# A change to a kernel

A Trainium2 kernel in raw Bass. Each change is traced through the code before it is run; then its result is given, and at the end why.

## The inputs

From the reference program:

~~~python
kernel_name = 'mk_seq_postln_d1_jaxref_r4_6c9aba'
~~~

The reference program's inputs, by name, type and shape:

~~~text
L0_attn_x: float32 [1, 4096, 256]
L0_attn_Wq: float32 [256, 256]
L0_attn_bq: float32 [256]
L0_attn_Wk: float32 [256, 64]
L0_attn_bk: float32 [64]
L0_attn_Wv: float32 [256, 64]
L0_attn_bv: float32 [64]
L0_attn_Wo: float32 [256, 256]
L0_attn_bo: float32 [256]
L0_ffn_W_r: float32 [256, 256]
L0_ffn_W_k: float32 [256, 256]
L0_ffn_W_v: float32 [256, 256]
L0_ffn_mu_r: float32 [256]
L0_ffn_mu_k: float32 [256]
~~~

## The kernel

This version passes the check below. Parts that the changes do not touch are left out, as marked.

~~~python
from contextlib import ExitStack
import concourse.bass as bass
from concourse import mybir
F32 = mybir.dt.float32
BF16 = mybir.dt.bfloat16
ALU = mybir.AluOpType
ACT = mybir.ActivationFunctionType
AX_X = mybir.AxisListType.X
P = 128
HEADS = 16
GROUPS = 4
HPG = HEADS // GROUPS
WINDOW = 128
BLK = 128
SUB = 32
NSUB = BLK // SUB
TILE_KEYS = WINDOW + SUB
SB_BLKS = 4
SB = SB_BLKS * BLK
NTILE = GROUPS * NSUB
TPB = 3
NMAXB = -(-NTILE // TPB)
NSCORE = 2 * GROUPS
# ... lines 24 to 26 left out
K_PART = (0, 0, 0, 1, 1, 2)
NREP = sum(Q_RUNS)
# ... lines 29 to 33 left out
def attention_channel_mix(nc, x_nat, x_feat, w_first, w_rest, out):
    S, D = out.shape[1], out.shape[2]
    DH = D // HEADS
    DKV = GROUPS * DH
    DC = D // P
    NBLK = S // BLK
    NSB = S // SB
    QCH = D // P
    NCH = QCH + 1
    ROWS = NREP * DH
    SCALE = float(DH) ** -0.5
    assert 2 * DKV == P and ROWS == 96 and NBLK % SB_BLKS == 0 and NSB % 2 == 0
    N_COLS = NCH + 2 * DC
    MU_COL = NCH
    assert QCH * 2 == HPG and GROUPS * SUB == BLK
    out_blk = out.rearrange("b (t p) d -> (b t) p d", p=BLK)
    q_dram = nc.dram_tensor("q_parts", [2, SB_BLKS, QCH, PARTS, P, BLK], BF16, kind="Internal").ap()
    k_dram = nc.dram_tensor("k_parts", [PARTS, DKV, S], BF16, kind="Internal").ap()
    SPILLS = 16 * PARTS * QCH
    K_STACKS = 16 * NREP
    Q_STACKS = 16 * len(Q_RUNS)
    WINDOW_OPS = 4
    MAX_IN = 16 * MPARTS
    with ExitStack() as ctx:
# ... lines 58 to 61 left out
        def sem(name):
            return ctx.enter_context(nc.semaphore(name))
        ident = sb("ident", [P, P])
        ident_b = sb("ident_b", [P, P], BF16)
        edge_f = sb("edge_f", [P, 2, SUB])
        first_f = sb("first_f", [P, NSUB, TILE_KEYS])
        first_mask = sb("first_mask", [P, NSUB, TILE_KEYS], BF16)
        first = sb("first", [P, N_COLS + DC * NCH * P])
        small_cols = first[:, 0:N_COLS]
        wqkv = first[:, N_COLS:].rearrange("p (c n) -> p c n", c=DC)
        rest_w = sb("rest_w", [P, D + DC * D + 3 * DC * D])
        bo_b = rest_w[:, 0:D]
        wo = rest_w[:, D:D + DC * D].rearrange("p (c n) -> p c n", c=DC)
        w_t = rest_w[:, D + DC * D:].rearrange("p (w c n) -> p w c n", w=3, c=DC)
# ... lines 76 to 78 left out
        x_in = sb("x_in", [P, 2, SB_BLKS, D])
        x_bo = sb("x_bo", [P, X_BO, D])
        x_t = sb("x_t", [P, 2, DC, SB])
        kv_proj = sb("kv_proj", [P, SB])
        rest = sb("rest", [P, NCH, SB])
        parts = sb("parts", [P, NCH, PARTS, SB], BF16)
        qs = sb("qs", [P, 2, SB_BLKS, HPG, GROUPS, BLK], BF16)
        ks = sb("ks", [P, 2, GROUPS, WINDOW + SB], BF16)
        vals = sb("vals", [P, 2, SB_BLKS, GROUPS, VCOL])
        q_tiles = sb("q_tiles", [P, 2, NTILE, HPG * SUB], BF16)
        windows = sb("windows", [P, 2, GROUPS, NSUB, TILE_KEYS], BF16)
        neg_max = sb("neg_max", [P, NTILE])
        max_parts = sb("max_parts", [P, NTILE, MPARTS], BF16)
        max_rows = sb("max_rows", [P, 2, SUB], BF16)
# ... lines 93 to 125 left out
        s_const = sem("s_const")
        s_masks = sem("s_masks")
        s_zero = sem("s_zero")
        s_idle = sem("s_idle")
        s_first = sem("s_first")
        s_restw = sem("s_restw")
        s_x = [sem("s_x0"), sem("s_x1")]
        s_xbo = sem("s_xbo")
        s_xt = [sem("s_xt0"), sem("s_xt1")]
        s_proj = sem("s_proj")
        s_pcp = sem("s_pcp")
        s_vtr = sem("s_vtr")
        s_val = sem("s_val")
        s_hi = sem("s_hi")
        s_rest = sem("s_rest")
        s_mid = sem("s_mid")
        s_lo = sem("s_lo")
        s_spill_k = sem("s_spill_k")
        s_spill_q = sem("s_spill_q")
        s_stack = sem("s_stack")
        s_stack0 = sem("s_stack0")
        s_tiles = sem("s_tiles")
        h_x = sem("h_x")
        h_proj = sem("h_proj")
        h_hi = sem("h_hi")
        h_pcp = sem("h_pcp")
        h_rest = sem("h_rest")
        h_mid = sem("h_mid")
        h_lo = sem("h_lo")
        h_spill_k = sem("h_spill_k")
        h_spill_q = sem("h_spill_q")
        h_stack_k = sem("h_stack_k")
        h_stack_q = sem("h_stack_q")
# ... lines 159 to 164 stand in the diff
        s_maxrow = sem("s_maxrow")
        s_maxin = sem("s_maxin")
        s_score = sem("s_score")
        s_exp = sem("s_exp")
        s_prob = sem("s_prob")
        s_av = sem("s_av")
        s_att_t = sem("s_att_t")
        s_atr = sem("s_atr")
        s_recip = sem("s_recip")
        s_att = sem("s_att")
        s_ctr = sem("s_ctr")
        s_att_c = sem("s_att_c")
        s_wo_ps = sem("s_wo_ps")
        s_y1 = sem("s_y1")
        s_ln1 = sem("s_ln1")
        s_rstd1 = sem("s_rstd1")
        s_shift1 = sem("s_shift1")
        s_x2 = sem("s_x2")
        s_x2tr = sem("s_x2tr")
        s_x2t = sem("s_x2t")
        s_x2p = sem("s_x2p")
        s_diff = sem("s_diff")
        s_mix = sem("s_mix")
        s_r = sem("s_r")
        s_k = sem("s_k")
        s_tanh = sem("s_tanh")
        s_relu = sem("s_relu")
        s_act_k = sem("s_act_k")
        s_v = sem("s_v")
        s_gated = sem("s_gated")
        s_y2 = sem("s_y2")
        s_ln2 = sem("s_ln2")
        s_rstd2 = sem("s_rstd2")
        s_shift2 = sem("s_shift2")
        s_out = sem("s_out")
        s_store = [sem("s_store0"), sem("s_store1")]
        def later(t, n):
            return not isinstance(t, int) or t >= n
        def at(j, par, d):
            return (j + d) % SB_BLKS, par ^ ((j + d) // SB_BLKS & 1)
# ... lines 205 to 210 stand in the diff
            return s * 8 + 16 - 8 * par
        def scored(t, i):
            if isinstance(t, int) and t == 0:
                return i // 2 + 1
            return t * NSCORE - NSCORE // 2 + i + 1
        def max_bank(t, j, i):
            if j in THREE_BANKS and later(t, 2):
                return (max_ps[0], max_ps[1], proj_ps)[i % 3]
            return max_ps[i % 2]
        LAST = NBLK - 1
        FIN = NBLK - 4
        def value_bank(u):
            return proj_ps if u == LAST else av_ps
        def r_bank(u):
            return max_ps[1] if u >= FIN else gen0
        def k_bank(u):
            return max_ps[0] if u >= FIN else gen0
        block = ctx.enter_context(nc.Block())
        def run(eng, start, step, finish):
            def superblock(s, par, left=2):
                for j in range(SB_BLKS if left else SB_BLKS - 1):
                    step(s, j, par, project=left > 0, coming=left > 1, maxima=left > 0 or j < SB_BLKS - 1,
                         scores=True)
            start()
            superblock(0, 0)
            for s in range(1, NSB - 3):
                superblock(s, s % 2)
            for left in (2, 1, 0):
                superblock(NSB - 1 - left, (NSB - 1 - left) % 2, left)
            finish()
        def behind(t, j, scores, n):
            return later(t, n) and (scores or j - n < SB_BLKS)
        @block.sync
        def _(sp):
            def load_x(s, par):
                if later(s, 2):
                    sp.wait_ge(s_proj, (s - 1) * NCH)
                    sp.nop(nofuse=True)
                sp.dma_start(x_t[:, par, :, cols(s)], x_feat[s][:, :, cols(s)]).then_inc(s_xt[par], 16)
            def load_rows(s, par):
                if later(s, 2):
                    sp.wait_ge(s_xbo, (s - 1) * SB_BLKS)
                    sp.nop(nofuse=True)
                sp.dma_start(x_in[:, par], x_nat[s]).then_inc(s_x[par], 16)
            def spill_q(s, par, m):
                sp.wait_ge(s_lo, s * NCH + m + 2)
                sp.nop(nofuse=True)
                j0 = 1 if s == 0 else 0
                for a in range(PARTS):
                    sp.dma_start(q_dram[par, j0:, m, a].rearrange("j p t -> p j t"),
                                 parts[:, 1 + m, a, j0 * BLK:].rearrange("p (j t) -> p j t", t=BLK)).then_inc(s_spill_q, 16)
            def spill_k(s):
                sp.wait_ge(s_lo, s * NCH + 1)
                sp.nop(nofuse=True)
                c = cols(s)
                sp.dma_start(k_dram[:, :, bass.ds(s * SB + c.start, SB - c.start)].rearrange("a p t -> p a t"),
                             parts[0:DKV, 0, :, c]).then_inc(s_spill_k, 16)
            def stack_k(s, par):
                sp.wait_ge(s_spill_k, s * 16 + 16)
                if later(s, 2):
                    sp.wait_ge(s_score, scored(s * SB_BLKS - SB_BLKS - 1, NSCORE - 1))
                sp.nop(nofuse=True)
                for r in range(NREP):
                    src = k_dram[K_PART[r]].rearrange("(g d) t -> d g t", d=DH)
                    if not later(s, 1):
                        sp.dma_start(ks[r * DH:(r + 1) * DH, par, :, WINDOW + BLK:], src[:, :, BLK:SB]).then_inc(s_stack_k, 16)
                    else:
                        sp.dma_start(ks[r * DH:(r + 1) * DH, par],
                                     src[:, :, bass.ds(s * SB - WINDOW, WINDOW + SB)]).then_inc(s_stack_k, 16)
            def stack_q(s, par, blocks, done):
                sp.wait_ge(s_spill_q, s * SPILLS + SPILLS)
                if later(s, 2):
                    sp.wait_ge(s_score, scored(s * SB_BLKS - SB_BLKS - 1, NSCORE - 1))
                for i, n in enumerate(Q_RUNS):
                    row = sum(Q_RUNS[:i]) * DH
                    sp.dma_start(qs[row:row + n * DH, par, blocks].rearrange("r j (m x) g t -> r (j m) (x g t)", m=QCH),
                                 q_dram[par, blocks, :, 0:n].rearrange("j m a (d y) t -> (a d) (j m) (y t)", d=DH)
                                 ).then_inc(done, 16)
            def head_spill_k():
                sp.wait_ge(h_lo, 1)
                sp.nop(nofuse=True)
                sp.dma_start(k_dram[:, :, head].rearrange("a p t -> p a t"), parts[0:DKV, 0, :, head]).then_inc(h_spill_k, 16)
            def head_spill_q(m):
                sp.wait_ge(h_lo, m + 2)
                sp.nop(nofuse=True)
                sp.dma_start(q_dram[0, 0, m].rearrange("a p t -> p a t"), parts[:, 1 + m, :, head]).then_inc(h_spill_q, 16)
            def head_stack_k():
                sp.wait_ge(h_spill_k, 16)
                sp.nop(nofuse=True)
                for r in range(NREP):
                    sp.dma_start(ks[r * DH:(r + 1) * DH, 0, :, WINDOW:WINDOW + BLK],
                                 k_dram[K_PART[r], :, head].rearrange("(g d) t -> d g t", d=DH)).then_inc(h_stack_k, 16)
            def max_in(t, j, par):
                sp.wait_ge(s_maxrow, t + 1)
                sp.nop(nofuse=True)
                for a in range(MPARTS):
                    sp.dma_start(qs[ROWS + a:ROWS + a + 1, par, j].rearrange("a h g t -> a (h g t)"),
                                 max_rows[a::MPARTS, j % 2]).then_inc(s_maxin, 16)
            def store(t, buf):
                sp.wait_ge(s_out, t + 1)
                sp.nop(nofuse=True)
                sp.dma_start(out_blk[t], out_t[:, buf]).then_inc(s_store[buf], 16)
            def load_head():
                sp.dma_start(x_t[:, 0, :, head], x_feat[0][:, :, head]).then_inc(h_x, 16)
# ... lines 315 to 328 stand in the diff
            def step(s, j, par, project, coming, maxima, scores):
# ... lines 330 to 340 stand in the diff
                if project and j == 2:
                    stack_q(s + 1, 1 - par, slice(1, SB_BLKS), s_stack)
                if project and j == 1:
                    stack_q(s + 1, 1 - par, slice(0, 1), s_stack0)
                if coming and j == 3:
                    load_rows(s + 2, par)
# ... lines 347 to 352 stand in the diff
                for u in range(LAST - 5, NBLK):
                    store(u, u % 2)
                for buf in range(2):
                    sp.wait_ge(s_store[buf], 16 * (NBLK // 2) + 1)
                    sp.nop(nofuse=True)
            run(sp, start, step, finish)
        @block.gpsimd
        def _(pool):
            def x_plus_bo(u):
                s, par, j = u // SB_BLKS, u // SB_BLKS % 2, u % SB_BLKS
                if u >= X_BO:
                    pool.wait_ge(s_y1, u - X_BO + 1)
                if u == 0:
                    pool.wait_ge(s_restw, 16)
                if j == 0:
                    pool.wait_ge(s_x[par], loaded(s, par))
                nc.gpsimd.tensor_tensor(x_bo[:, u % X_BO], x_in[:, par, j], bo_b, ALU.add).then_inc(s_xbo, 1)
            def low_part(s, m):
                pool.wait_ge(s_mid, s * NCH + m + 1)
                c = cols(s)
                nc.gpsimd.tensor_tensor(parts[:, m, 2, c], rest[:, m, c], parts[:, m, 1, c], ALU.subtract).then_inc(s_lo, 1)
            def head_low(m):
                pool.wait_ge(h_mid, m + 1)
                nc.gpsimd.tensor_tensor(parts[:, m, 2, head], rest[:, m, head], parts[:, m, 1, head], ALU.subtract).then_inc(h_lo, 1)
            def mask(t, i, buf):
                pool.wait_ge(s_exp, scored(t, i))
                pool.nop(nofuse=True)
                v = probs[:, buf, i].rearrange("p (h q) -> p h q", q=BLK)
# ... lines 381 to 391 left out
                rstd(u, var1, mv1, rstd1, shift1, s_ln1, s_rstd1, s_shift1)
            def second_rstd(u):
                b = u % 2
                rstd(u, var2[b], mv2[b], rstd2[b], shift2[b], s_ln2, s_rstd2, s_shift2)
            def difference(u):
                pool.wait_ge(s_x2t, u + 1)
                if u:
                    pool.wait_ge(s_mix, u * 4)
                if u and u % SB_BLKS == 0:
                    pool.wait_ge(s_x2p, u // SB_BLKS)
                k0 = u % SB_BLKS * BLK
                nc.gpsimd.tensor_tensor(diff[:, :, :], x2_t[:, :, k0 + 1:k0 + 1 + BLK], x2_t[:, :, k0:k0 + BLK],
                                        ALU.subtract).then_inc(s_diff, 1)
            def constants():
                nc.gpsimd.memset(minus_half[:, :], -0.5).then_inc(s_const, 1)
                nc.gpsimd.memset(ident[:, :], 0.0).then_inc(s_const, 1)
                nc.gpsimd.memset(edge_f[:, :, :], 0.0).then_inc(s_const, 1)
                pool.wait_ge(s_const, 3)
                nc.gpsimd.affine_select(out=ident[:, :], in_=ident[:, :], compare_op=ALU.not_equal, fill=1.0, base=0,
                                        pattern=[[-1, P]], channel_multiplier=1).then_inc(s_ident, 1)
                pool.wait_ge(s_ident, 1)
                nc.gpsimd.affine_select(out=edge_f[ROWS:P, 0], in_=edge_f[ROWS:P, 0], compare_op=ALU.is_gt, fill=MASKED,
                                        base=0, pattern=[[1, SUB]], channel_multiplier=-1).then_inc(s_const, 1)
                nc.gpsimd.affine_select(out=edge_f[ROWS:P, 1], in_=edge_f[ROWS:P, 1], compare_op=ALU.is_ge, fill=MASKED,
                                        base=0, pattern=[[-1, SUB]], channel_multiplier=1).then_inc(s_const, 1)
                pool.wait_ge(s_const, 5)
                nc.gpsimd.memset(first_f[:, :, :], 0.0).then_inc(s_const, 1)
                pool.wait_ge(s_const, 6)
# ... lines 420 to 436 stand in the diff
                low_part(1, 1)
                low_part(1, 2)
            def step(s, j, par, project, coming, maxima, scores):
                t = s * SB_BLKS + j
                ahead = project and later(s, 1)
                f2, f3, f4 = (behind(t, j, scores, n) for n in (2, 3, 4))
                if ahead and j == 0:
                    low_part(s + 1, 1)
                if f3:
                    difference(t - 3)
                if scores:
                    mask(t, 1, j % 2)
                if scores and t:
                    mask(t, 2, j % 2)
                if f2:
                    first_rstd(t - 2)
                if scores and t:
                    mask(t, 0, j % 2)
                if f2 and t < NBLK:
                    x_plus_bo(t)
                if scores:
                    mask(t, 5, j % 2)
                if scores and t:
                    mask(t, 4, j % 2)
                if scores:
                    mask(t, 3, j % 2)
                if coming and j == 3:
                    low_part(s + 2, 0)
# ... lines 465 to 496 left out
        def _(act):
            def high_part(s, m, ps=None):
                act.wait_ge(s_proj, s * NCH + m + 1)
                if later(s, 1):
# ... lines 501 to 511 left out
                if m == 0:
                    if later(s, 1):
                        act.wait_ge(s_vtr, s)
                    nc.scalar.activation(kv_proj[:, c], (ps or proj_ps)[:, c], ACT.Identity,
                                         bias=small_cols[:, 0:1]).then_inc(s_pcp, 1)
            def middle_part(s, m):
                act.wait_ge(s_rest, s * NCH + m + 1)
                c = cols(s)
                nc.scalar.copy(parts[:, m, 1, c], rest[:, m, c]).then_inc(s_mid, 1)
            def head_high(m):
                if m == 0:
                    act.wait_ge(s_first, 16)
                act.wait_ge(h_proj, m + 1)
                nc.scalar.activation(parts[:, m, 0, head], head_bank(m)[:, head], ACT.Identity,
                                     bias=small_cols[:, m:m + 1]).then_inc(h_hi, 1)
                if m == 0:
                    nc.scalar.activation(kv_proj[:, head], head_bank(m)[:, head], ACT.Identity,
                                         bias=small_cols[:, 0:1]).then_inc(h_pcp, 1)
            def head_middle(m):
                act.wait_ge(h_rest, m + 1)
                nc.scalar.copy(parts[:, m, 1, head], rest[:, m, head]).then_inc(h_mid, 1)
            def exps(t, i, buf):
                act.wait_ge(s_score, scored(t, i))
                if i <= 1 and later(t, 2):
                    act.wait_ge(s_av, t - 1)
                nc.scalar.activation(probs[:, buf, i], score_ps[i % 2][:, :], ACT.Exp, scale=SCALE).then_inc(s_exp, 1)
            def window_copy(t, s, j, par, half):
                if half == 0:
                    if t == 0:
                        act.wait_ge(s_zero, 1)
                        act.wait_ge(h_stack_k, K_STACKS)
                    elif t == 1 or j == 0:
                        act.wait_ge(s_stack_k, s * K_STACKS + K_STACKS)
# ... lines 545 to 555 stand in the diff
            def att_c_copy(u):
                act.wait_ge(s_ctr, u + 1)
                nc.scalar.copy(att_c[:, :, :],
                               value_bank(u)[:, 0:D].rearrange("p (c q) -> p c q", q=BLK)).then_inc(s_att_c, 1)
            def first_norm(u):
                act.wait_ge(s_shift1, u + 1)
                if u >= 3:
                    act.wait_ge(s_x2tr, u - 2)
                    act.wait_ge(s_y2, u - 2)
                nc.scalar.activation(x2[:, u % 3], y1[:, :], ACT.Identity, bias=shift1[:, 0:1],
                                     scale=rstd1[:, 0:1]).then_inc(s_x2, 1)
            def x2_t_copy(u):
                act.wait_ge(s_x2tr, u + 1)
                if u >= SB_BLKS:
                    act.wait_ge(s_mix, (u - 2) * 4)
                k0 = 1 + u % SB_BLKS * BLK
                nc.scalar.copy(x2_t[:, :, k0:k0 + BLK],
                               gen1[:, 0:DC * BLK].rearrange("p (c q) -> p c q", q=BLK)).then_inc(s_x2t, 1)
            def tanh(u):
                act.wait_ge(s_r, u + 1)
                if u >= FIN:
                    act.wait_ge(s_gated, u)
                nc.scalar.activation(tanh_r[:, :], r_bank(u)[:, 0:D], ACT.Tanh, scale=0.5).then_inc(s_tanh, 1)
            def relu(u):
                act.wait_ge(s_k, u + 1)
                nc.scalar.activation(relu_k[:, :, :], k_bank(u)[:, 0:DC * BLK].rearrange("p (c q) -> p c q", q=BLK),
                                     ACT.Relu).then_inc(s_relu, 1)
            def square(u):
                act.wait_ge(s_relu, u + 1)
                nc.scalar.activation(act_k[:, :, :], relu_k[:, :, :], ACT.Square).then_inc(s_act_k, 1)
            def second_norm(u):
                act.wait_ge(s_shift2, u + 1)
                if u >= 2:
                    act.wait_ge(s_store[u % 2], 16 * (u // 2) + 1)
                nc.scalar.activation(out_t[:, u % 2], y2[u % 2][:, :], ACT.Identity, bias=shift2[u % 2][:, 0:1],
                                     scale=rstd2[u % 2][:, 0:1]).then_inc(s_out, 1)
            def head_stack_q():
                act.wait_ge(h_spill_q, 16 * QCH)
                for i, n in enumerate(Q_RUNS):
                    row = sum(Q_RUNS[:i]) * DH
# ... lines 596 to 607 stand in the diff
                loads()
                head_high(0)
                head_high(1)
                head_middle(0)
                head_high(2)
# ... lines 613 to 634 stand in the diff
                middle_part(1, 2)
            def step(s, j, par, project, coming, maxima, scores):
                t = s * SB_BLKS + j
                ahead = project and later(s, 1)
                f1, f2, f3, f5 = (behind(t, j, scores, n) for n in (1, 2, 3, 5))
                more = maxima and (project or j < SB_BLKS - 2)
                s2 = s if j < SB_BLKS - 2 else s + 1
                j2, p2 = at(j, par, 2)
                if ahead and j == 0:
                    middle_part(s + 1, 1)
                if more:
                    window_copy(t + 2, s2, j2, p2, 0)
                if coming and j == 3:
                    high_part(s + 2, 0)
                if scores and t:
                    exps(t, 0, j % 2)
                if scores:
                    exps(t, 1, j % 2)
                if scores and t:
                    exps(t, 2, j % 2)
                if scores:
                    exps(t, 3, j % 2)
                if more:
                    window_copy(t + 2, s2, j2, p2, 1)
                    window_copy(t + 2, s2, j2, p2, 2)
                if f1:
                    att_t_copy(t - 1)
                if f2:
                    first_norm(t - 2)
# ... lines 664 to 671 left out
                if more:
                    window_copy(t + 2, s2, j2, p2, 3)
# ... lines 674 to 731 left out
        def _(dve):
            def rest_part(s, m, ps=None):
                dve.wait_ge(s_hi, s * NCH + m + 1)
                if m == 0:
                    dve.wait_ge(s_pcp, s + 1)
                if later(s, 1):
                    dve.wait_ge(s_lo, s * NCH - NCH + m + 1)
# ... lines 739 to 749 left out
            def val_copy(s, par):
                dve.wait_ge(s_vtr, s + 1)
                if later(s, 2):
                    dve.wait_ge(s_av, s * SB_BLKS - 3)
                nc.vector.tensor_copy(vals[:, par, :, :, 0:DH],
                                      proj_ps[:, 0:SB].rearrange("p (j x g d) -> p j x g d", x=2, g=GROUPS, d=DH)[:, :, 1]
                                      ).then_inc(s_val, 1)
            def tile_q(t, s, j, par):
                if t == 0:
                    dve.wait_ge(h_stack_q, Q_STACKS)
                elif j == (1 if s == 0 else 0):
                    dve.wait_ge(s_stack0, s * Q_STACKS + Q_STACKS)
                elif j == (2 if s == 0 else 1):
                    dve.wait_ge(s_stack, s * Q_STACKS + Q_STACKS)
                nc.vector.tensor_copy(q_tiles[0:ROWS, j % 2].rearrange("r n (h q) -> r n h q", q=SUB),
                                      qs[0:ROWS, par, j].rearrange("r h g (n q) -> r (g n) h q", q=SUB)
                                      ).then_inc(s_tiles, 1)
            def tile_max(t, j, i):
                n = min(TPB, NTILE - TPB * i)
                dve.wait_ge(s_maxsc, t * NMAXB + i + 1)
                nc.vector.tensor_reduce(neg_max[:, TPB * i:TPB * i + n],
                                        max_bank(t, j, i)[:, 0:n * TILE_KEYS].rearrange("p (n k) -> p n k", k=TILE_KEYS),
                                        AX_X, ALU.max, negate=True).then_inc(s_max, 1)
            def turn_max(t, j):
# ... lines 774 to 778 left out
                if later(t, 2):
# ... lines 780 to 816 left out
            def normalise(u):
# ... lines 818 to 824 left out
                nc.vector.tensor_tensor(att[:, :].rearrange("p (g h v) -> p h g v", g=GROUPS, v=DH),
                                        acc[:, :, :, 0:DH], rc.to_broadcast([P, HPG, GROUPS, DH]),
                                        ALU.mult).then_inc(s_att, 1)
            def first_residual(u):
                dve.wait_ge(s_wo_ps, u + 1)
                dve.wait_ge(s_xbo, u + 1)
                if u:
                    dve.wait_ge(s_x2, u)
                nc.vector.tensor_tensor(y1[:, :], gen1[:, 0:D], x_bo[:, u % X_BO],
                                        ALU.add).then_inc(s_y1, 1)
                moments(u, y1, s_y1, stats1, mv1, var1, s_ln1)
            def constants():
                nc.vector.memset(idle_rows[:, :], 0.0).then_inc(s_idle, 1)
                nc.vector.memset(windows[ROWS:P].rearrange("r b g n k -> r (b g n) k")[:, :, SUB:WINDOW], 0.0).then_inc(s_masks, 1)
                nc.vector.memset(ks[0:ROWS, 0, :, 0:WINDOW], 0.0).then_inc(s_zero, 1)
                dve.wait_ge(s_ident, 1)
                nc.vector.tensor_copy(ident_b[:, :], ident[:, :]).then_inc(s_masks, 1)
                dve.wait_ge(s_const, 5)
                dve.wait_ge(s_masks, 2)
                for buf in range(2):
                    nc.vector.tensor_copy(q_tiles[ROWS:P, buf].rearrange("r n (h q) -> r (n h) q", q=SUB),
                                          ident_b[ROWS:P, ROWS:P].unsqueeze(1).to_broadcast([SUB, NTILE * HPG, SUB])
                                          ).then_inc(s_masks, 1)
                    for e, k0 in enumerate((0, WINDOW)):
                        nc.vector.tensor_copy(windows[ROWS:P, buf, :, :, k0:k0 + SUB].rearrange("r g n k -> r (g n) k"),
                                              edge_f[ROWS:P, e].unsqueeze(1).to_broadcast([SUB, NTILE, SUB])
                                              ).then_inc(s_masks, 1)
            def fills():
                nc.vector.memset(vals[:, :, :, :, DH:DH + 1], 1.0).then_inc(s_zero, 1)
                nc.vector.memset(vals[:, :, :, :, DH + 1:], 0.0).then_inc(s_zero, 1)
                nc.vector.memset(x2_t[:, :, 0:1], 0.0).then_inc(s_zero, 1)
                for buf in range(2):
                    nc.vector.memset(out_t[:, buf, 0:1], 0.0).then_inc(s_store[buf], 1)
# ... lines 858 to 877 stand in the diff
                tile_max(0, 0, 2)
                tile_max(0, 0, 3)
# ... lines 880 to 888 stand in the diff
                t = s * SB_BLKS + j
                ahead = project and later(s, 1)
                f1, f2, f3, f4 = (behind(t, j, scores, n) for n in (1, 2, 3, 4))
                jn = (j + 1) % SB_BLKS
                if maxima:
                    tile_max(t + 1, jn, 0)
                    tile_max(t + 1, jn, 1)
                    tile_max(t + 1, jn, 2)
                if f3:
                    token_before(t - 3)
                if maxima:
                    tile_max(t + 1, jn, 3)
                if f2:
                    first_residual(t - 2)
                if f4:
                    gate(t - 4)
                if f3:
                    mixed(t - 3, 0)
                if coming and j == 3:
                    rest_part(s + 2, 0)
                if maxima:
                    tile_max(t + 1, jn, 4)
                    tile_max(t + 1, jn, 5)
                if f3:
                    mixed(t - 3, 1)
                if maxima:
                    turn_max(t + 1, j + 1)
                if maxima and (project or j < SB_BLKS - 2):
                    tile_q(t + 2, s if j < SB_BLKS - 2 else s + 1, *at(j, par, 2))
# ... lines 918 to 954 left out
        def _(pe):
            def head_chunk(m):
# ... lines 957 to 959 left out
                for c in range(DC):
                    ins = nc.tensor.matmul(head_bank(m)[:, head], wqkv[:, c, m * P:(m + 1) * P], x_t[:, 0, c, head],
                                           start=(c == 0), stop=(c == DC - 1))
                ins.then_inc(h_proj, 1)
            def project_chunk(s, m, par, ps=None):
                if m == 0:
                    pe.wait_ge(s_xt[par], loaded(s, par))
                    if later(s, 2):
                        pe.wait_ge(s_val, s)
                    if later(s, 2):
                        pe.wait_ge(s_max, (s - 1) * SB_BLKS * NMAXB)
                elif ps is None:
                    pe.wait_ge(s_rest, s * NCH + m)
                    if m == 1:
                        pe.wait_ge(s_pcp, s + 1)
                    if m == 2 and later(s, 2):
                        pe.wait_ge(s_max, ((s - 1) * SB_BLKS + 2) * NMAXB)
                if s == 1:
                    pe.wait_ge(h_rest, m + 1)
                q = cols(s)
                for c in range(DC):
                    ins = nc.tensor.matmul((ps or proj_ps)[:, q], wqkv[:, c, m * P:(m + 1) * P], x_t[:, par, c, q],
                                           start=(c == 0), stop=(c == DC - 1))
                ins.then_inc(s_proj, 1)
            def v_turn(s):
                pe.wait_ge(s_pcp, s + 1)
                if s == 0:
                    pe.wait_ge(s_ident, 1)
                    pe.wait_ge(h_pcp, 1)
                if s == 1:
                    pe.wait_ge(s_val, 1)
                else:
                    pe.wait_ge(s_rest, s * NCH + (NCH if later(s, 1) else 1))
                if later(s, 2):
                    pe.wait_ge(s_max, ((s - 1) * SB_BLKS + 3) * NMAXB)
                for b in range(SB_BLKS):
                    ins = nc.tensor.transpose(proj_ps[:, b * BLK:(b + 1) * BLK],
                                              kv_proj[:, b * BLK:(b + 1) * BLK], ident[:, :])
                ins.then_inc(s_vtr, 1)
            def max_scores(t, j, par, i, s=0, project=False):
                if t == 0 and i == 0:
                    pe.wait_ge(s_zero, 4)
# ... lines 1002 to 1008 stand in the diff
                    if later(t, 1):
                        pe.wait_ge(s_max, t * NMAXB)
                elif j in THREE_BANKS and later(t, 2):
                    if i == 2:
                        if project and later(s, 1) and j == 1:
                            pe.wait_ge(s_rest, s * NCH + NCH + 2)
                        elif project and later(s, 1) and j == 2:
                            pe.wait_ge(s_rest, s * NCH + 2 * NCH)
                        else:
                            pe.wait_ge(s_val, s + 2 if project else s + 1)
                    elif i > 2:
                        pe.wait_ge(s_max, t * NMAXB + i - 2)
                elif i >= 2:
                    pe.wait_ge(s_max, t * NMAXB + i - 1)
                tiles = range(TPB * i, min(TPB * (i + 1), NTILE))
                out_ps = max_bank(t, j, i)[:, 0:len(tiles) * TILE_KEYS]
                for k, tile in enumerate(tiles):
                    g, n = tile // NSUB, tile % NSUB
                    dst = out_ps[:, k * TILE_KEYS:(k + 1) * TILE_KEYS]
                    if not later(t, 1):
                        nc.tensor.matmul(dst, ident_b[:, :], first_mask[:, n], start=(k == 0), stop=False,
                                         skip_group_check=True)
                    ins = nc.tensor.matmul(dst, q_tiles[:, j % 2, tile], windows[:, j % 2, g, n],
                                           start=(k == 0 and later(t, 1)), stop=(k == len(tiles) - 1), skip_group_check=True)
                ins.then_inc(s_maxsc, 1)
# ... lines 1034 to 1041 stand in the diff
                    pe.wait_ge(s_exp, scored(t, i) - 2)
                elif i > 1:
                    pe.wait_ge(s_exp, scored(t, i) - 1)
                k0 = j * BLK + (WINDOW if i % 2 else 0)
                nc.tensor.matmul(score_ps[i % 2][:, :].rearrange("p (h q) -> p h q", q=BLK),
                                 ks[0:ROWS + MPARTS, par, g, k0:k0 + BLK], qs[0:ROWS + MPARTS, par, j, :, g, :],
                                 start=True, stop=True).then_inc(s_score, 1)
            def values(t, j, par, half):
                if t == LAST:
                    pe.wait_ge(s_prob, scored(t, NSCORE - 2 + half))
                elif half == 0:
                    pe.wait_ge(s_prob, scored(t, NSCORE - 1))
                    if later(t, 1):
                        pe.wait_ge(s_att_c, t)
                jk, pk = at(j, par, half - 1)
                if half or later(t, 1):
                    for g in range(GROUPS):
                        ins = nc.tensor.matmul(value_bank(t)[g * VCOL:(g + 1) * VCOL, :], vals[:, pk, jk, g, :],
                                               probs[:, j % 2, 2 * g + half], start=(half == 0 or not later(t, 1)),
                                               stop=(half == 1), skip_group_check=True)
                if half:
                    ins.then_inc(s_av, 1)
            def keep_running(out_ps, n):
                pe.wait_ge(s_idle, 1)
                for _ in range(n):
                    nc.tensor.matmul(out_ps[:, :], idle_rows[:, 0:P], idle_rows[:, :], start=True, stop=True)
            def second_product(u):
                pe.wait_ge(s_act_k, u + 1)
                if u >= FIN:
# ... lines 1071 to 1119 left out
            def output_product(u):
                if u == 0:
                    pe.wait_ge(s_restw, 16)
# ... lines 1123 to 1149 left out
            def step(s, j, par, project, coming, maxima, scores):
                t = s * SB_BLKS + j
                ahead = project and later(s, 1)
# ... lines 1153 to 1155 left out
                if maxima:
# ... lines 1157 to 1159 left out
                if maxima:
# ... lines 1161 to 1163 left out
                if maxima:
# ... lines 1165 to 1169 left out
                if maxima:
# ... lines 1171 to 1175 left out
                if maxima:
# ... lines 1177 to 1179 left out
                if maxima:
# ... lines 1181 to 1248 left out
def kernel(**inputs):
# ... lines 1250 to 1255 left out
    B, S, D = x.shape
    DH = D // HEADS
    NSB, DC = B * S // SB, D // P
    x_nat = x.reshape(NSB, SB_BLKS, P, D).transpose(0, 2, 1, 3)
    x_feat = x.reshape(NSB, SB, DC, P).transpose(0, 3, 2, 1)
    def by_lane(a):
        return a.reshape(a.shape[:-1] + (GROUPS, 2, 2, DH)).swapaxes(-4, -3).swapaxes(-3, -1).reshape(a.shape)
# ... lines 1263 to 1269 left out
    w_rest = np.concatenate([np.broadcast_to(given("L0_attn_bo"), (P, D))]
# ... lines 1271 to 1273 left out
    for name, a in (("x_nat", x_nat), ("x_feat", x_feat), ("w_first", w_first), ("w_rest", w_rest)):
# ... lines 1275 to 1280 left out
~~~

## The check

Each version is built for the chip and then run in the instruction-level simulator with its race detector on. The run must end, and the outputs must be finite and agree with the reference within bounds. A version can fail by a data race, a semaphore race, a deadlock, NaN or inf, wrong values, a read of memory that it has not written, or a refusal by the build. The simulator fills memory that was never written with NaN and refuses most reads of bytes that still belong to an earlier tile. The race detector takes semaphore waits and drains, with what follows from them, as order. Queue order serves between TensorE's matmuls and transposes, except in the row-tile case below; on another engine it does not order a compute instruction's write after an earlier compute instruction's read, whatever the distance. It also counts as data races, when nothing orders them, two engines on one PSUM bank and 32-partition quadrant, reads included; two matmuls from different row tiles of one tiling mode into one bank and quadrant; and two Pool instructions in which different Q7 cores both read or both write the same 16 partitions, the cores being counted from each operand's start partition. A wait on an engine's compute instruction covers its earlier compute instructions. Most reads of SBUF or PSUM bytes last written under another tensor's name are refused, padding included.

## Change 1, to the kernel above

~~~diff
--- before.py
+++ after.py
@@ -159,6 +159,7 @@
         s_ones = sem("s_ones")
         s_stack_k = sem("s_stack_k")
         s_window = sem("s_window")
+        s_window_v = sem("s_window_v")
         s_maxsc = sem("s_maxsc")
         s_max = sem("s_max")
         s_mx = sem("s_mx")
@@ -205,6 +206,11 @@
         head = slice(0, BLK)
         def cols(s):
             return slice(BLK if s == 0 else 0, SB)
+        def sliding(par, j, g, n):
+            src = ks[0:ROWS, par, g:g + n, j * BLK:j * BLK + TILE_KEYS]
+            (lanes, rows), (g_step, _), (k_step, _) = src.ap
+            return bass.AP(src.tensor, src.offset,
+                           [[lanes, rows], [g_step, n], [k_step * SUB, NSUB], [k_step, TILE_KEYS]])
         def head_bank(m):
             return (gen0, gen1, av_ps)[m]
         def loaded(s, par):
@@ -315,14 +321,16 @@
             def start():
                 load_head()
                 load_x(0, 0)
+                load_x(1, 1)
+                sp.dma_start(rest_w[:, :], w_rest).then_inc(s_restw, 16)
                 head_spill_k()
                 head_spill_q(0)
                 head_spill_q(1)
                 head_stack_k()
                 spill_k(0)
                 spill_q(0, 0, 0)
+                stack_k(0, 0)
                 spill_q(0, 0, 1)
-                stack_k(0, 0)
                 stack_q(0, 0, slice(1, 2), s_stack0)
                 max_in(0, 0, 0)
                 stack_q(0, 0, slice(2, SB_BLKS), s_stack)
@@ -330,11 +338,14 @@
                 t = s * SB_BLKS + j
                 if j == 3 and s + 3 < NSB:
                     load_x(s + 3, 1 - par)
+                first = s == 0 and j == 0
+                if first:
+                    max_in(1, 1, 0)
                 if project and j == 0:
                     spill_k(s + 1)
                     spill_q(s + 1, 1 - par, 0)
                     stack_k(s + 1, 1 - par)
-                if maxima:
+                if maxima and not first:
                     max_in(t + 1, *at(j, par, 1))
                 if project and j == 0:
                     spill_q(s + 1, 1 - par, 1)
@@ -347,6 +358,7 @@
                 if project and j == 1:
                     if s == 0:
                         load_x(2, 0)
+                        load_rows(1, 1)
                 if behind(t, j, scores, 5):
                     store(t - 5, (j - 5) % 2)
             def finish():
@@ -420,17 +432,23 @@
                 nc.gpsimd.affine_select(out=first_f[:, :, :], in_=first_f[:, :, :], compare_op=ALU.is_ge, fill=MASKED,
                                         base=-WINDOW, pattern=[[SUB, NSUB], [1, TILE_KEYS]],
                                         channel_multiplier=0).then_inc(s_const, 1)
-                pool.wait_ge(s_const, 7)
-                nc.gpsimd.memset(ks[ROWS:P, 0], 1.0).then_inc(s_ones, 1)
-                pool.wait_ge(s_ones, 1)
+            def ones(par):
+                if par:
+                    pool.wait_ge(s_lo, NCH)
+                else:
+                    pool.wait_ge(h_lo, NCH)
+                nc.gpsimd.memset(ks[ROWS:P, par], 1.0).then_inc(s_ones, 1)
+                pool.wait_ge(s_ones, par + 1)
             def start():
                 constants()
                 head_low(0)
                 head_low(1)
                 head_low(2)
+                ones(0)
                 low_part(0, 0)
                 low_part(0, 1)
                 low_part(0, 2)
+                ones(1)
                 x_plus_bo(0)
                 low_part(1, 0)
                 x_plus_bo(1)
@@ -545,11 +563,7 @@
                     if later(t, 2):
                         act.wait_ge(s_maxsc, (t - 1) * NMAXB)
                 g, n = GROUPS // WINDOW_OPS * half, GROUPS // WINDOW_OPS
-                src = ks[0:ROWS, par, g:g + n, j * BLK:j * BLK + TILE_KEYS]
-                (lanes, rows), (g_step, _), (k_step, _) = src.ap
-                sliding = bass.AP(src.tensor, src.offset,
-                                  [[lanes, rows], [g_step, n], [k_step * SUB, NSUB], [k_step, TILE_KEYS]])
-                nc.scalar.copy(windows[0:ROWS, j % 2, g:g + n], sliding).then_inc(s_window, 1)
+                nc.scalar.copy(windows[0:ROWS, j % 2, g:g + n], sliding(par, j, g, n)).then_inc(s_window, 1)
             def att_t_copy(u):
                 act.wait_ge(s_av, u + 1)
                 nc.scalar.copy(att_t[:, :], value_bank(u)[:, :]).then_inc(s_att_t, 1)
@@ -596,12 +610,10 @@
                     act.dma_start(qs[row:row + n * DH, 0, 0].rearrange("r (m x) g t -> r m (x g t)", m=QCH),
                                   q_dram[0, 0, :, 0:n].rearrange("m a (d y) t -> (a d) m (y t)", d=DH)
                                   ).then_inc(h_stack_q, 16)
+            def first_rows():
+                act.dma_start(x_in[:, 0], x_nat[0]).then_inc(s_x[0], 16)
             def loads():
                 act.dma_start(first[:, :], w_first).then_inc(s_first, 16)
-                act.dma_start(x_t[:, 1], x_feat[1]).then_inc(s_xt[1], 16)
-                act.dma_start(rest_w[:, :], w_rest).then_inc(s_restw, 16)
-                act.dma_start(x_in[:, 0], x_nat[0]).then_inc(s_x[0], 16)
-                act.dma_start(x_in[:, 1], x_nat[1]).then_inc(s_x[1], 16)
                 act.wait_ge(s_const, 1)
                 nc.scalar.activation(warm[:, :], minus_half[:, :], ACT.Exp)
             def start():
@@ -613,22 +625,19 @@
                 head_middle(1)
                 head_middle(2)
                 high_part(0, 0, proj_ps)
+                head_stack_q()
                 high_part(0, 1, max_ps[0])
                 middle_part(0, 0)
                 high_part(0, 2, max_ps[1])
                 middle_part(0, 1)
                 middle_part(0, 2)
-                head_stack_q()
+                first_rows()
                 window_copy(0, 0, 0, 0, 0)
                 window_copy(0, 0, 0, 0, 1)
-                window_copy(0, 0, 0, 0, 2)
-                window_copy(0, 0, 0, 0, 3)
                 high_part(1, 0, gen0)
                 high_part(1, 1, gen1)
                 window_copy(1, 0, 1, 0, 0)
                 window_copy(1, 0, 1, 0, 1)
-                window_copy(1, 0, 1, 0, 2)
-                window_copy(1, 0, 1, 0, 3)
                 middle_part(1, 0)
                 high_part(1, 2, av_ps)
                 middle_part(1, 1)
@@ -858,20 +867,25 @@
             def mask_copy():
                 dve.wait_ge(s_const, 7)
                 nc.vector.tensor_copy(first_mask[:, :, :], first_f[:, :, :]).then_inc(s_masks, 1)
-            def ones():
-                nc.vector.memset(ks[ROWS:P, 1], 1.0).then_inc(s_zero, 1)
+            def window_half(t):
+                if t == 0:
+                    dve.wait_ge(h_stack_k, K_STACKS)
+                else:
+                    dve.wait_ge(s_stack_k, K_STACKS)
+                g = GROUPS // 2
+                nc.vector.tensor_copy(windows[0:ROWS, t, g:], sliding(0, t, g, GROUPS - g)).then_inc(s_window_v, 1)
             def start():
                 constants()
                 head_rest(0)
                 head_rest(1)
                 head_rest(2)
                 fills()
+                mask_copy()
                 rest_part(0, 0, proj_ps)
                 rest_part(0, 1, max_ps[0])
                 rest_part(0, 2, max_ps[1])
                 val_copy(0, 0)
-                mask_copy()
-                ones()
+                window_half(0)
                 tile_q(0, 0, 0, 0)
                 tile_max(0, 0, 0)
                 tile_max(0, 0, 1)
@@ -880,9 +894,10 @@
                 tile_max(0, 0, 4)
                 tile_max(0, 0, 5)
                 turn_max(0, 0)
+                window_half(1)
+                tile_q(1, 0, 1, 0)
                 rest_part(1, 0, gen0)
                 rest_part(1, 1, gen1)
-                tile_q(1, 0, 1, 0)
                 rest_part(1, 2, av_ps)
                 val_copy(1, 1)
             def step(s, j, par, project, coming, maxima, scores):
@@ -1002,7 +1017,11 @@
                     pe.wait_ge(s_masks, 9)
                 if i == 0:
                     pe.wait_ge(s_tiles, t + 1)
-                    pe.wait_ge(s_window, (t + 1) * WINDOW_OPS)
+                    if not later(t, 2):
+                        pe.wait_ge(s_window, (t + 1) * WINDOW_OPS // 2)
+                        pe.wait_ge(s_window_v, t + 1)
+                    else:
+                        pe.wait_ge(s_window, (t + 1) * WINDOW_OPS - WINDOW_OPS)
                     if later(t, 1):
                         pe.wait_ge(s_max, t * NMAXB - 1)
                 elif i == 1:
@@ -1034,8 +1053,7 @@
             def score(t, j, par, i):
                 g = i // 2
                 if t == 0 and i == 1:
-                    pe.wait_ge(s_ones, 1)
-                    pe.wait_ge(s_zero, 5)
+                    pe.wait_ge(s_ones, 2)
                 if i == 0 or (i == 1 and not later(t, 1)):
                     pe.wait_ge(s_maxin, t * MAX_IN + MAX_IN)
                 if later(t, 1):
~~~

### Trace

1. Hunks in order.
 - New semaphore `s_window_v`, and helper `sliding(par, j, g, n)` (source AP over `ks`).
 - SP start: `load_x(1, 1)` and the `rest_w` DMA arrive from ACT; `stack_k(0, 0)` moves before `spill_q(0, 0, 1)`.
 - SP step: at s=0, j=0 `max_in(1, 1, 0)` goes before `spill_k(1)`; `load_rows(1, 1)` goes to s=0, j=1.
 - Pool: `ones(par)` fills `ks[ROWS:P, par]` for both buffers, counted on `s_ones`; the `s_const` 7 wait goes.
 - ACT: `window_copy` uses `sliding`; loads move out, `first_rows()` is added, `head_stack_q()` moves earlier, halves 2 and 3 of windows 0 and 1 go.
 - DVE: `window_half(t)` added, `ones` removed, `mask_copy` and `tile_q(1, 0, 1, 0)` move earlier.
 - PE: waits on `s_window`, `s_window_v`, and `s_ones` 2 in place of `s_ones` 1 plus `s_zero` 5.

2. Window coverage. ACT half 0 gives g=0, n=1; half 1 gives g=1, n=1. `window_half` takes g=2, n=2, so groups 2 and 3. Destination `windows[0:ROWS, t, 2:]` is [96, 2, 4, 160]; source is [96, 2, 4, 160]. The three dims unpack from a slice that keeps the group dim. All bytes the PE reads are covered.

3. Window counts. t=0: `(0+1)*4//2` = 2 and `s_window_v` 1. t=1: 8//2 = 4 and 2. ACT emits two each, so 4 after window 1. t=2: 12-4 = 8, and ACT has 4+4 = 8. t=10: 44-4 = 40, and ACT has 4+9*4 = 40. The last t has 4+4(t-1) = 4t again. The counts meet exactly.

4. Does `window_half(0)` read `ks` columns 0..127 before DVE's own memset is visible? It reads columns 0 to 96+160 = 256. The memset `ks[0:ROWS, 0, :, 0:WINDOW]` is DVE's, and the Trainium skill (VectorE page) warns that DRAIN does not make a same-engine read-after-write safe. `window_half` has no `s_zero` wait. However, `constants()` runs `dve.wait_ge(s_masks, 2)`, met only after the `ident_b` copy, which follows the memset in DVE order; a wait on an engine's compute instruction covers its earlier compute instructions. Columns 128..255 come from `head_stack_k`, and all six DMAs are awaited by `h_stack_k` at 96. Closed.

5. `window_half(1)` reads columns 128..383: the first half is already awaited, the rest comes from `stack_k(0, 0)`, awaited by `s_stack_k` 96. Can `stack_k(1)` increments meet that wait? SP issues them after `max_in(1, 1, 0)` waits `s_maxrow` 2, which comes from `turn_max(1, 1)` in the DVE step, behind `window_half(1)`. No mixture is possible.

6. Reuse of windows buffer 0: ACT `window_copy(2)` waits `s_maxsc` (2-1)*6 = 6, and those matmuls waited on `s_window_v` 1. Write after write and write after read are ordered. Buffer 1 at t=3 waits 12, likewise. The later overwrite of `ks` par 0 by `stack_k(2)` waits on scores that follow those matmuls.

7. Pool `ones(0)`: operand starts at partition 96, so by the check's rule its cores differ from those of the neighbours that start at 0. Before it, `pool.wait_ge(h_lo, NCH)` is met by `head_low(2)` and covers the `first_f` select too. After it, `s_ones` 1 is awaited. `ones(1)` waits `s_lo` 3 from `low_part(0, 2)`, then `s_ones` 2 before `x_plus_bo(0)`. Bracketed on both sides. The select on `first_f` and `head_low(0)` both start at 0, so the same cores serve both. The DVE reader of `first_f` keeps its own `dve.wait_ge(s_const, 7)`.

8. Score waits: `s_ones` 2 covers both `ks` buffers' rows 96 up. `s_zero` now totals 4: one `ks` memset, two `vals`, one `x2_t`; `max_scores` at t=0 waits 4, so dropping the wait for 5 loses nothing. `s_masks` still reaches 9: 2+6+1.

9. Does `max_in(1, 1, 0)` ahead of `spill_k(1)` close a cycle? `s_maxrow` 2 needs `tile_max(1, ..)`, which needs DVE start finished: `rest_part(1, m)` needs `s_hi`, `s_lo` 1..3 and, for `parts` reuse, at most superblock 0 spills, all issued in SP start. Windows 1 need `stack_k(0, 0)`; `tile_q(1)` needs `s_stack0`, issued before `max_in(0, 0, 0)`. Nothing printed needs superblock 1 spills until `tile_q(4)` and `window_copy(4)`. The order of `score(0, 1)` against `max_scores(1, ..)` in the PE step is left out.

10. ACT `head_stack_q` before `high_part(0, 1)`: it waits `h_spill_q` 32, needing `h_lo` 3, needing `head_middle(2)`, already issued. Pool passes `constants`; DVE `mask_copy` needs only Pool's select, earlier in Pool order. No circle.

11. Moved loads. `s_xt[1]`: `loaded(1, 1)` = 8+16-8 = 16, one DMA. `x_in[:, 0]`: `s_x[0]` 16 from ACT, and `load_rows(2, 0)` waits `s_xbo` 4 before adding. `x_in[:, 1]`: issued at s=0, j=1; first reader `x_plus_bo(4)` is at s=1, j=0, waiting 16. `load_rows(3, 1)` waits `s_xbo` 8. `rest_w` keeps the `s_restw` 16 waits.

12. `tile_q(1, ..)` before `rest_part(1, ..)`: first write of `q_tiles` rows of buffer 1; `s_tiles` reaches 2 in the same sequence. `stack_k(0, 0)` earlier waits only `s_spill_k` 16; the spill counts for q stay 96 before `stack_q`.

13. Weighing: no fault follows from the printed lines. The riskiest new access is DVE's read of `ks` columns 0..127 in `window_half(0)`, closed by `dve.wait_ge(s_masks, 2)`; next is the 96-start Pool memset, closed by `h_lo`/`s_lo` and `s_ones` waits. What remains open is hidden PE order. The forecast is a pass.

Verdict before the run: it passes the check (chance of passing: 84 in 100).

### Result

The version passed the check.

## Why change 1 passed

A near version failed with a data race:

~~~text
RaceCondition: Serialization hazard (Pool instruction with Q7 core 6 writing SBUF partitions 96-111 then Pool instruction with Q7 core 0 writing SBUF partitions 96-111): the earlier instruction is Pool instruction #16 and engine Pool is only synchronized with Pool instructions through #13 when the current instruction issues; two Q7 cores both reading, or both writing, the same 16 SBUF partitions at the same time can corrupt data and hang the Pool engine (seen on trn2 hardware). Make the Pool engine wait for the earlier instruction's completion before it issues the current one.
Earlier instruction:
[cut]
~~~

From that version to this one:

~~~diff
--- before.py
+++ after.py
@@ -434,5 +434,8 @@
                                         channel_multiplier=0).then_inc(s_const, 1)
             def ones(par):
-                pool.wait_ge(s_const, 7)
+                if par:
+                    pool.wait_ge(s_lo, NCH)
+                else:
+                    pool.wait_ge(h_lo, NCH)
                 nc.gpsimd.memset(ks[ROWS:P, par], 1.0).then_inc(s_ones, 1)
                 pool.wait_ge(s_ones, par + 1)
~~~

The place most easily broken is the pair of new Pool memsets in `ones(par)`. `ks[ROWS:P, par]` starts at partition 96, so core 0 writes partitions 96-111. The neighbouring `low_part` and `head_low` subtractions write operands that start at 0, so core 6 writes 96-111 there. The message states the rule: two Q7 cores writing the same 16 partitions need a wait for the earlier instruction's completion.

Here `pool.wait_ge(h_lo, NCH)` holds `ones(0)` until the third `head_low` is complete, and `pool.wait_ge(s_lo, NCH)` holds `ones(1)` until `low_part(0, 2)` is. After each memset, `pool.wait_ge(s_ones, par + 1)` guards the next start-at-0 instruction.

The near version waited on `pool.wait_ge(s_const, 7)` in both calls. That value is reached at the `first_f` select, so it says nothing about the subtractions issued since. Its message reports an earlier instruction with core 6, unsynchronized, then core 0 on 96-111. After `constants()` only the `ones` memsets start at partition 96, so the pair is a subtraction and one `ones` memset; the cut message does not name which of them.

Before the change the only Pool memset of these rows sat in `constants()`, directly after the select, so the same `s_const` wait did cover its predecessor.

On a chip. No chip run of this version is shown, and a pass in the simulator leaves that open.

The trace in hindsight. The forecast was right. Step 7 decided it: it set the start-at-96 operand against its start-at-0 neighbours and closed both sides with the `h_lo`, `s_lo` and `s_ones` waits. Step 9 left open the order of PE scores against the next block's maxima, which rests on left-out lines; the pass settles for the simulator that no deadlock arises there. The pass also agrees with step 4, that `dve.wait_ge(s_masks, 2)` covers the `ks` memset before `window_half(0)`. Step 13 ranked that read above the Pool memset; the near version shows the memset was the place a small edit breaks.

To carry over. When a Pool instruction whose operand starts at another partition is moved behind other Pool work, check that its wait is on the completion of its new last predecessor, not on the one it followed before, and that the next instruction waits for it too.
